# A change to a kernel

A Trainium2 kernel in raw Bass. Each change is traced through the code before it is run; then its result is given, and at the end why.

## The inputs

From the reference program:

~~~python
kernel_name = 'mk_flamingo_gated_d1_seqx_r2_8d81c7'
~~~

The reference program's inputs, by name, type and shape:

~~~text
x: float32 [8, 512, 512]
ctx_1024: float32 [8, 512, 512]
mask_BxS2_ik0: int32 [8, 512]
g_xattn: float32 [1]
g_ffn: float32 [1]
L0_xattn_gamma: float32 [512]
L0_xattn_ctx_gamma: float32 [512]
L0_xattn_Wq: float32 [512, 1024]
L0_xattn_Wkv: float32 [512, 128]
L0_xattn_Wout: float32 [1024, 512]
L0_xattn_Wff1: float32 [512, 4096]
L0_xattn_Wff2: float32 [2048, 512]
L0_ffn_slot_query: float32 [1, 16, 512]
L0_ffn_d_Wq: float32 [512, 512]
L0_ffn_d_Wk: float32 [512, 512]
L0_ffn_d_Wv: float32 [512, 512]
L0_ffn_d_Wo: float32 [512, 512]
L0_ffn_d_bq: float32 [512]
L0_ffn_d_bk: float32 [512]
L0_ffn_d_bv: float32 [512]
L0_ffn_d_bo: float32 [512]
L0_ffn_c_Wq: float32 [512, 512]
L0_ffn_c_Wk: float32 [512, 512]
L0_ffn_c_Wv: float32 [512, 512]
L0_ffn_c_Wo: float32 [512, 512]
L0_ffn_c_bq: float32 [512]
L0_ffn_c_bk: float32 [512]
L0_ffn_c_bv: float32 [512]
L0_ffn_c_bo: float32 [512]
L0_ffn_e_ln_g: float32 [16, 512]
L0_ffn_e_ln_b: float32 [16, 512]
L0_ffn_e_W1: float32 [16, 512, 2048]
L0_ffn_e_b1: float32 [16, 2048]
L0_ffn_e_Wg: float32 [16, 512, 2048]
L0_ffn_e_bg: float32 [16, 2048]
L0_ffn_e_W2: float32 [16, 2048, 512]
L0_ffn_e_b2: float32 [16, 512]
~~~

## The kernel

This version passes the check below. Parts that the changes do not touch are left out, as marked.

~~~python
import concourse.bass as bass
from concourse import mybir
from contextlib import ExitStack
F32 = mybir.dt.float32
F32R = mybir.dt.float32r
I32 = mybir.dt.int32
ALU = mybir.AluOpType
ACT = mybir.ActivationFunctionType
AX = mybir.AxisListType
P = 128
B, S, D = 8, 512, 512
KT = D // P
TT = S // P
# ... lines 14 to 21 left out
def plain(ap):
    return ap.bitcast(F32)
# ... lines 24 to 26 left out
class Memory:
    def __init__(self, nc, stage, whole, taken=None):
        self.nc, self.stage, self.whole, self.taken = nc, stage, whole, taken
    def sbuf(self, name, shape, dtype=F32):
        return self.stage.enter_context(self.nc.sbuf_tensor(name, shape, dtype))
    def bank(self, name):
        return self.stage.enter_context(self.nc.psum_tensor(name, [P, 512], F32))
    def sem(self, name):
        if self.taken is None:
            return self.whole.enter_context(self.nc.semaphore(name))
        self.taken.append(self.nc.alloc_semaphore(name=name))
        return self.taken[-1]
def rows_mean_var(nc, stats, mean, var, half):
# ... lines 40 to 42 left out
    v.tensor_tensor(mean, col(1), col(4), ALU.add)
    v.tensor_tensor(var, col(2), col(5), ALU.add)
    v.drain()
    v.tensor_scalar(mean, mean, 0.5, None, ALU.mult)
# ... lines 47 to 81 left out
def cross_attention(nc, whole, taken, I, ident, gates, many, first, x1_d, xnT_d, t_d, PIECES):
    with ExitStack() as stage:
        mem = Memory(nc, stage, whole, taken)
        pair_bank = lambda name: stage.enter_context(nc.psum_tensor(name, [P, 2, 512], F32))
        x_v = I["x"].rearrange("b (t p) d -> b p t d", p=P)
# ... lines 87 to 102 left out
        ROWS = TT + 1
        stats = mem.sbuf("stats", [P, ROWS, 6])
        mv = mem.sbuf("mean_var", [P, ROWS, 2])
        spread, rstd = (mem.sbuf(n, [P, ROWS]) for n in ("spread", "rstd"))
        mean = lambda n: mv[:, n, 0:1]
        xin = mem.sbuf("xin", [P, TT, D])
# ... lines 109 to 149 left out
        x_in, c_in, mask_in, masks_in = (mem.sem(n) for n in ("x_in", "c_in", "mask_in", "masks_in"))
# ... lines 151 to 153 left out
        x1_out = whole.enter_context(nc.semaphore("x1_out"))
# ... lines 155 to 159 left out
        g_ready, g_free = mem.sem("g_ready"), mem.sem("g_free")
# ... lines 161 to 183 left out
        with nc.Block() as block:
            @block.sync
            def _(sp):
# ... lines 187 to 198 left out
                def following(b):
                    if b + 1 < B:
                        sp.wait_ge(g_ready, turned("x", b, KT - 1))
                        sp.dma_start(xin[:, :, :], x_v[b + 1]).then_inc(x_in, 16)
                    if b + 1 < B:
                        sp.wait_ge(g_ready, turned("c", b, 0))
# ... lines 205 to 210 left out
                for t in range(TT):
                    sp.dma_start(xin[:, t, :], x_v[0][:, t, :]).then_inc(first_in[t // 2], 16)
# ... lines 213 to 229 left out
                for b in range(B):
                    if b:
                        sp.wait_ge(x1_out, b * (TT * 16))
                    for t in range(TT):
                        sp.dma_start(x_rows[:, t, :], x_v[b][:, t, :]).then_inc(xres_in, 16)
# ... lines 235 to 245 left out
                    if b == late:
                        sp.wait_ge(g_ready, len(order))
# ... lines 248 to 256 left out
            def _(pe):
# ... lines 258 to 261 left out
                def turn_first():
                    for t in range(TT):
                        pe.wait_ge(x_normed, t + 1)
                        for k in range(KT):
                            last = nc.tensor.transpose(bank_of("x", 0, k)[:, t * P:(t + 1) * P], xin[:, t, k * P:(k + 1) * P], ident[:, :])
                            if t == TT - 1:
                                last.then_inc(g_ready, 1)
                def turn_x(b, k):
# ... lines 270 to 272 left out
                    for t in range(TT):
                        last = nc.tensor.transpose(bank[:, t * P:(t + 1) * P], xin[:, t, k * P:(k + 1) * P], ident[:, :])
                    last.then_inc(g_ready, 1)
                def turn_context(b):
                    pe.wait_ge(c_normed, b + 1)
                    bank = claim("c", b, 0)
                    for k in range(KT):
                        last = nc.tensor.transpose(bank[:, k * P:(k + 1) * P], craw[:, k * P:(k + 1) * P], ident[:, :])
                    last.then_inc(g_ready, 1)
                def keys_values(b):
# ... lines 283 to 296 left out
                    last.then_inc(g_ready, 1)
                def queries(b, i):
# ... lines 299 to 312 left out
                    last.then_inc(g_ready, 1)
# ... lines 314 to 329 left out
                def turn_maxima(b):
# ... lines 331 to 333 left out
                    for t in range(TT):
                        last = nc.tensor.transpose(OB[0:MC, 0, t * P:(t + 1) * P], m_rows[:, t, :], ident[:, :])
# ... lines 336 to 388 left out
                nc.tensor.transpose(OB[:, 0, 0:B * TT], bias_rows, ident[0:B * TT, 0:B * TT])
                nc.tensor.matmul(OB[0:1, 1, 0:B * TT], live_col, ident[0:B * TT, 0:B * TT], start=True, stop=True).then_inc(flags_turned, 1)
# ... lines 391 to 450 left out
            def _(act):
                def high_x(b, k):
                    if k == 0 and b:
                        act.wait_ge(xnT_out, b * 32)
                    act.wait_ge(g_ready, turned("x", b, k))
                    nc.scalar.activation(nT_hi[:, k, :], bank_of("x", b, k)[:, :], ACT.Copy, scale=gam[:, 0, k:k + 1]).then_inc(x_hi_done, 1)
                def high_context(b):
                    act.wait_ge(g_ready, turned("c", b, 0))
                    nc.scalar.copy(two(cT_hi[:, :, :]), bank_of("c", b, 0)[:, :]).then_inc(c_hi_done, 1)
                def high_queries(b, i):
                    act.wait_ge(g_ready, turned("q", b, i))
                    nc.scalar.activation(q_hi[:, i, :], bank_of("q", b, i)[:, :], ACT.Copy, scale=q_scale).then_inc(q_hi_done, 1)
                def deviations(n):
# ... lines 464 to 467 left out
                    nc.scalar.activation(rstd[:, rows], spread[:, rows], ACT.Exp, scale=-0.5).then_inc(rstd_ready, 1)
# ... lines 469 to 492 left out
                def high_wq(k):
                    act.wait_ge(wq_in[k], 16)
                    nc.scalar.copy(wq_hi[:, k, :], raw_wq[k]).then_inc(wq_hi_done, 1)
# ... lines 496 to 538 left out
            def _(pool):
                nc.gpsimd.memset(ident[:, :], 0.0)
                nc.gpsimd.drain()
                nc.gpsimd.affine_select(out=ident[:, :], in_=ident[:, :], compare_op=ALU.not_equal, fill=1.0,
# ... lines 543 to 552 left out
                def norm(n):
                    src = craw[:, :] if n == 0 else xin[:, n - 1, :]
                    last = nc.gpsimd.tensor_scalar(src, src, mean(n), rstd[:, n:n + 1], ALU.subtract, ALU.mult)
                    if n == 0:
                        last.then_inc(c_normed, 1)
                    if n == ROWS - 1:
                        last.then_inc(x_normed, 1)
# ... lines 560 to 566 left out
                for n in range(1, ROWS):
                    norm(n)
                pool.wait_ge(rstd_ready, 4)
                norm(0)
                for j in range(1, HP // 2):
                    split_wo(j)
                for b in range(B):
                    for i in range(HP):
                        if b + 2 < B:
# ... lines 576 to 578 left out
                            for n in rows:
                                norm(n)
# ... lines 581 to 594 left out
            def _(dve):
                def row_stats(b, rows):
                    for n in rows:
# ... lines 598 to 601 left out
                        elif n == 1:
                            dve.wait_ge(x_in, b * 16)
                        nc.vector.bn_stats(stats[:, n, :], craw[:, :] if n == 0 else xin[:, n - 1, :])
# ... lines 605 to 633 left out
                def keys_values(b):
                    dve.wait_ge(g_ready, turned("kv", b, 0))
# ... lines 636 to 688 left out
                nc.vector.tensor_scalar(minus[:, :], ident[:, :], -1.0, None, ALU.mult)
# ... lines 690 to 710 left out
                for t in range(TT):
                    nc.vector.tensor_scalar(xin[:, t, :], xin[:, t, :], mean(1 + t), rstd[:, 1 + t:2 + t], ALU.subtract, ALU.mult).then_inc(x_normed, 1)
# ... lines 713 to 736 left out
                nc.vector.tensor_scalar(craw[:, :], craw[:, :], mean(0), rstd[:, 0:1], ALU.subtract, ALU.mult).then_inc(c_normed, 1)
# ... lines 738 to 804 left out
def several_blocks(nc, whole, taken, I, ident, gates, many, x1_d):
    with ExitStack() as stage:
        mem = Memory(nc, stage, whole, taken)
        x_v = I["x"].rearrange("b (t p) d -> b p t d", p=P)
# ... lines 809 to 823 left out
        mean, var, spread, rstd = (mem.sbuf(f"all_{n}", [P, 2 * TT]) for n in ("mean", "var", "spread", "rstd"))
# ... lines 825 to 832 left out
        bank = [mem.bank(f"all_bank{i}") for i in range(8)]
        weights_in, rows_in, x1_out = (mem.sem(f"all_{n}") for n in ("weights_in", "rows_in", "x1_out"))
# ... lines 835 to 844 left out
        with nc.Block() as block:
            @block.sync
            def _(sp):
                with sp.If(sp.value_load(many[0:1, 0:1], min_val=0, max_val=1) == 1):
# ... lines 849 to 855 left out
                    with sp.Fori(0, B) as b:
                        sp.dma_start(rows[:, 0:TT, :], of(c_v, b)).then_inc(rows_in, 16)
                        sp.dma_start(rows[:, TT:2 * TT, :], of(x_v, b)).then_inc(rows_in, 16)
                        sp.dma_start(x_rows[:, :, :], of(x_v, b)).then_inc(rows_in, 16)
                        sp.dma_start(mask_i, mask[bass.ds(b, 1), :]).then_inc(rows_in, 16)
# ... lines 861 to 864 left out
            def _(pe):
                with pe.If(pe.value_load(many[0:1, 0:1], min_val=0, max_val=1) == 1):
                    pe.wait_ge(weights_in, 96)
                    with pe.Fori(0, B) as b:
                        D, A = b * DVE_N, b * ACT_N
                        after(pe, dve_step, D + 2)
                        for n in range(2):
                            for k in range(KT):
                                for t in range(TT):
                                    last = nc.tensor.transpose(bank[n * KT + k][:, t * P:(t + 1) * P], rows[:, n * TT + t, k * P:(k + 1) * P], ident[:, :])
# ... lines 875 to 889 left out
                        for n, (i, odd, t) in enumerate(turns):
# ... lines 891 to 896 left out
                            for j in range(TT):
                                last = nc.tensor.transpose(bank[1][:, j * P:(j + 1) * P], prob[:, j * P:(j + 1) * P], ident[:, :])
# ... lines 899 to 910 left out
            def _(act):
                with act.If(act.value_load(many[0:1, 0:1], min_val=0, max_val=1) == 1):
                    act.wait_ge(weights_in, 96)
                    with act.Fori(0, B) as b:
                        D, T = b * DVE_N, b * PE_N
# ... lines 916 to 930 left out
            def _(dve):
                with dve.If(dve.value_load(many[0:1, 0:1], min_val=0, max_val=1) == 1):
                    nc.vector.memset(ones[:, :], 1.0)
                    dve.wait_ge(weights_in, 96)
                    with dve.Fori(0, B) as b:
                        T, A = b * PE_N, b * ACT_N
                        after(dve, rows_in, b * 64 + 64)
# ... lines 938 to 941 left out
                        rows_mean_var(nc, stats[:, :, :], mean[:, :], var[:, :], spread[:, :])
# ... lines 943 to 945 left out
                        nc.vector.reciprocal(rstd[:, :], spread[:, :])
                        nc.vector.drain()
                        for n in range(2 * TT):
                            last = nc.vector.tensor_scalar(rows[:, n, :], rows[:, n, :], mean[:, n:n + 1], rstd[:, n:n + 1], ALU.subtract, ALU.mult)
# ... lines 950 to 979 left out
class FirstGroup:
    def __init__(self, nc, whole, plan, I, xnT_d):
        self.nc, self.I, self.xnT_d = nc, I, xnT_d
# ... lines 983 to 996 left out
    def high_parts(self, act):
        act.wait_ge(self.raw_in, 32)
        for raw, hi, lo in self.places():
            self.nc.scalar.copy(hi, raw).then_inc(self.a_hi, 1)
# ... lines 1001 to 1004 left out
def feed_forward(nc, whole, I, gates, early, turned_place, x_stats, load_slot, x1_begun, x1_d, xnT_d, t_d, made_pieces):
    with ExitStack() as stage:
        mem = Memory(nc, stage, whole)
        x_v = x1_d.rearrange("b (t p) d -> b p t d", p=P)
# ... lines 1009 to 1040 left out
        x_in, x_out = ([mem.sem(f"ff_x_{n}{i}") for i in range(2)] for n in ("in", "out"))
# ... lines 1042 to 1065 left out
        def sync(sp, slot):
# ... lines 1067 to 1085 left out
            def load_x(pair, i):
                sp.dma_start(xs[i][:, :, :], x_v[2 * pair + i]).then_inc(x_in[i], 16)
            def store_x(pair, i):
                sp.wait_ge(down_taken, chunk_over(pair * CHUNKS + CHUNKS - 1) - (TT if i == 0 else 0))
                sp.dma_start(x_v[2 * pair + i], xs[i][:, :, :]).then_inc(x_out[i], 16)
# ... lines 1091 to 1289 left out
        def scalar(act, slot):
            def high_a(f):
# ... lines 1292 to 1296 left out
                nc.scalar.copy(hi[:, 0, 0:2, :].rearrange("p i n -> p (i n)"), raw[:, 0, :]).then_inc(a_hi, 1)
                nc.scalar.copy(hi[:, 0, 6, :], raw[:, 1, HK:]).then_inc(a_hi, 1)
                if f < PLAIN:
                    nc.scalar.copy(a21[:, f, 0, :], raw[:, 1, 0:HK]).then_inc(a_hi, 1)
            def high_s(f):
                act.wait_ge(s_made, step_of[f])
                nc.scalar.copy(w1_of(f)[:, 0, 2:6, :].rearrange("p i n -> p (i n)"), s_sums[:, :]).then_inc(s_hi, 1)
            def high_w2(f):
# ... lines 1305 to 1310 left out
                nc.scalar.copy(w2[f % 4][:, 0, :], raw2[f % 2][:, :]).then_inc(w2_hi, 1)
# ... lines 1312 to 1325 left out
            def high_u(n, i):
# ... lines 1327 to 1329 left out
                nc.scalar.copy(u[n % 4][:, i, 0, :], (first, second)[i][n % 2][:, :]).then_inc(u_hi, 1)
            def keep_p1(n):
                act.wait_ge(product[A11_B11], seven(n))
                act.wait_ge(u_made, 2 * (n - 2) + 2)
                nc.scalar.copy(gate0[n % 2][:, :], up_bank(n, A11_B11)[:, :]).then_inc(p1_kept, 1)
# ... lines 1335 to 1442 left out
        def vector(dve, slot):
# ... lines 1444 to 1494 left out
            def residual(g, tiles):
                pair = g // CHUNKS
                for t in tiles:
                    i, m = t // TT, g * TILES + t
                    if g % CHUNKS == 0 and t % TT == 0:
                        dve.wait_ge(x_in[i], 16 * (pair + 1))
# ... lines 1501 to 1558 left out
def slot_places(nc, stack, low_bytes):
    sbuf = lambda name, shape: stack.enter_context(nc.sbuf_tensor(name, shape, F32))
    w = {n: sbuf(f"d_w{n}", [P, KT, D]) for n in "ovkq"}
    sbuf("to_slot_rows", [P, (low_bytes - 4 * (B * TT * 6 + 4 * KT * D)) // 4 + 2 * KT * HS + 2 * KT * D])
    xin = sbuf("y_xin", [P, TT, D])
# ... lines 1564 to 1566 left out
    return w, xin, vectors
def load_slot_vectors(sp, I, vectors, small_in):
    sp.dma_start(vectors["sq"][:, :], I["L0_ffn_slot_query"].rearrange("o s d -> (o s) d")).then_inc(small_in, 16)
    for n in "kq":
        sp.dma_start(vectors[f"{n}_col"][:, :], I[f"L0_ffn_d_b{n}"].rearrange("(k p) -> p k", p=P), allow_slow_non_contiguous=True).then_inc(small_in, 16)
class SlotSteps:
    def __init__(self, second_rows, turn_weights, make_queries, make_products, turn_first_rows, first_copies, first_statistics, keep_queries, keep_products, keep_first_rows):
        self.second_rows = second_rows
        self.turn_weights, self.make_queries, self.make_products, self.turn_first_rows = turn_weights, make_queries, make_products, turn_first_rows
        self.first_copies, self.first_statistics = first_copies, first_statistics
        self.keep_queries, self.keep_products, self.keep_first_rows = keep_queries, keep_products, keep_first_rows
def slot_attention(nc, whole, I, ident, x_stats, slot_w, weights_in, wo_in, xin, x_in, vectors, small_in, ff, x1_stored, ff_down, low_bytes, o2T, hT, x1_d, yT_d):
    with ExitStack() as stage:
        mem = Memory(nc, stage, whole)
        x_v = x1_d.rearrange("b (t p) d -> b p t d", p=P)
        CH = P // SD
        with ExitStack() as after_prelude:
            over = Memory(nc, after_prelude, whole)
            over.sbuf("values_out_weights_place", [P, 2, KT, D])
            e_gain, e_shift, h_in, o1 = (over.sbuf(n, [P, D]) for n in ("e_gain", "e_shift", "h_in", "o1"))
            oT = over.sbuf("oT_s", [P, KT, P])
            b2 = over.sbuf("e_b2_rows", [E, D])
            bo_rows = over.sbuf("bo_rows", [P, D])
        mem.sbuf("slot_weights_place", [P, 4, KT, D])
        every = mem.sbuf("every", [NS, P])
        mean, var, rstd, half = (mem.sbuf(f"y_{n}", [P, B * TT]) for n in ("mean", "var", "rstd", "half"))
        columns = mem.sbuf("slot_columns", [P, 32])
        shift, top, nb, total, mv, *inv = (columns[:, 2 * i:2 * i + 2] for i in (0, 1, 2, 3, 5, 4, 10))
        last_rstd, spare_col = columns[:, 22:23], columns[:, 30:31]
        sd, bv_col, stat1 = columns[:, 12:13], columns[:, 16:16 + KT], columns[:, 24:30]
        used = 4 * (B * TT * 6 + 4 * KT * D + P + 4 * B * TT + 32)
        second_pT = [mem.sbuf(f"pT_{part}_even", [P, TT, HS], F32R) for part in ("hi", "lo")]
        mem.sbuf("slot_filler", [P, (low_bytes - used) // 4 - 2 * TT * HS])
        with nc.sbuf_tensor("e_w1_0", [P, KT, FF], F32) as first_w1:
# ... lines 1601 to 1607 stand in the diff
        yn = [mem.sbuf(f"yn_{part}", [P, 2, TT, D], F32R) for part in ("hi", "lo")]
        with nc.sbuf_tensor("e_w2_0", [P, FF // P, D], F32) as first_w2:
            pass
        yT = [mem.sbuf(f"yT_{part}", [P, KT, S], F32R) for part in ("hi", "lo")]
        pT = [second_pT, [mem.sbuf(f"pT_{part}_odd", [P, TT, HS], F32R) for part in ("hi", "lo")]]
        prob = mem.sbuf("d_prob", [P, 2, S])
        z = mem.sbuf("z", [P, 2, D])
        zT = mem.sbuf("zT", [P, KT, SH, B, NS])
        with nc.sbuf_tensor("e_w2_1", [P, FF // P, D], F32) as second_w2:
            pass
        wq, wk, wv, wo = (slot_w[n] for n in "qkvo")
        sq, bk_col, bq_col = (vectors[n] for n in ("sq", "k_col", "q_col"))
        down_ready, down_taken, all_tiles = ff_down
        mem.sbuf("vectors_place", [P, 18 * 256 + 576 + D + 2 * 8])
        own_rows = mem.sbuf("own_rows", [P, CH])
        sqT = mem.sbuf("sqT", [P, KT, NS])
        qT = mem.sbuf("qT", [P, KT, NS])
        q_diag = mem.sbuf("q_diag", [P, KT, CH, NS])
        G = [mem.bank(f"slot_general{i}") for i in range(6)]
# ... lines 1627 to 1632 stand in the diff
        built, copied, kept = (mem.sem(f"d_{n}") for n in ("built_by_pe", "copied_by_act", "kept_by_dve"))
        BUILT = {what: n + 1 for n, what in enumerate(
            ["slot_queries_turned", *(f"w_turned{c}" for c in range(KT)), "q", *(f"A{g}" for g in range(CH)), "shift", "slots_out", "o", "o2_turned", "h_turned"])}
        COPIED = {what: n + 1 for n, what in enumerate(["first_rstd", *(f"wkT{c}" for c in range(KT)), *(f"A_hi{g}" for g in range(CH)), "other_rstd", "last_rstd"])}
        KEPT = {what: n + 1 for n, what in enumerate(
            ["first_variances", "sqT", "qT", "q_diag", *(f"A_lo{g}" for g in range(CH)), "shift", "other_variances", "oT", "o1", "last_variance", "h_in"])}
        order = [("y", 0, k) for k in range(KT)]
        for b in range(B):
            order += [("zt", b - 2, i) for i in range(2)] if b >= 2 else []
            order += [("z", b - 1, 0)] if b >= 1 else []
            order += [("y", b + 1, k) for k in range(KT)] if b + 1 < B else []
            order += [("p", b, i) for i in range(2)]
            order += [("z", b - 1, 1)] if b >= 1 else []
        order += [("zt", B - 2, i) for i in range(2)] + [("z", B - 1, i) for i in range(2)] + [("zt", B - 1, i) for i in range(2)]
        use = {what: n for n, what in enumerate(order)}
        bank_at = lambda n: n % len(G)
        bank_of = lambda *what: G[bank_at(use[what])]
        done = lambda *what: use[what] + 1
        splits = [what for what in order if what[0] in "yp"]
        split_done = {what: n + 1 for n, what in enumerate(splits)}
        heads = lambda t, g: t.rearrange("p k (c g s) -> p g k c s", c=KT, g=CH)[:, g]
        small = lambda bank: bank[:, 0:KT * KT * NS].rearrange("p (k c s) -> p k c s", k=KT, c=KT)
# ... lines 1655 to 1663 stand in the diff
                sp.wait_ge(g_hi, split_done["y", b, KT - 1])
                sp.dma_start(yT_d[0][b], plain(yT[0][:, :, :])).then_inc(yT_out[0], 16)
                sp.wait_ge(g_free, done("y", b, KT - 1))
                sp.dma_start(yT_d[1][b], plain(yT[1][:, :, :])).then_inc(yT_out[1], 16)
            x_out, all_stores = x1_stored
            keep(0)
            sp.dma_start(bv_col[:, :], I["L0_ffn_d_bv"].rearrange("(k p) -> p k", p=P), allow_slow_non_contiguous=True).then_inc(gains_in, 16)
            for i in range(2):
# ... lines 1672 to 1678 stand in the diff
                if b < 4:
                    load_w2_part(sp, second_w2, I["L0_ffn_e_W2"][1], b, w2_in[1])
                if b == 5:
                    sp.dma_start(b2[:, :], I["L0_ffn_e_b2"]).then_inc(gains_in, 16)
                    sp.dma_start(bo_rows[:, :], I["L0_ffn_d_bo"].unsqueeze(0).to_broadcast([P, D])).then_inc(gains_in, 16)
                    for n in range(B):
                        sp.dma_start(o1[n * NS:(n + 1) * NS, :], I["L0_ffn_slot_query"].rearrange("o s d -> (o s) d")).then_inc(gains_in, 16)
                if b == 6:
                    for n in range(B):
                        sp.dma_start(e_gain[n * NS:(n + 1) * NS, :], I["L0_ffn_e_ln_g"]).then_inc(gains_in, 16)
                        sp.dma_start(e_shift[n * NS:(n + 1) * NS, :], I["L0_ffn_e_ln_b"]).then_inc(gains_in, 16)
            sp.wait_ge(yn_lo_done, B)
            sp.wait_ge(scored, B * 2)
            load_w1(sp, first_w1, I["L0_ffn_e_W1"][0], w1_in[0])
            sp.wait_ge(g_ready, done("z", B - 1, 1))
            load_w1(sp, first_wg, I["L0_ffn_e_Wg"][0], wg_in[0])
            for part in range(2):
                sp.wait_ge(yT_out[part], B * 16)
            sp.wait_ge(g_ready, len(order))
            load_w2(sp, first_w2, I["L0_ffn_e_W2"][0], w2_in[0])
        def claim(pe, *what):
            n = use[what]
            if n >= len(G):
                pe.wait_ge(g_free, n - len(G) + 1)
            elif bank_at(n) < CH:
                pe.wait_ge(kept, KEPT[f"A_lo{bank_at(n)}"])
            else:
                pe.wait_ge(kept, KEPT["shift"])
            return bank_of(*what)
        def turn_rows(pe, b):
            pe.wait_ge(y_ready, b + 1)
# ... lines 1710 to 1716 stand in the diff
            for k in range(KT):
                last = nc.tensor.transpose(G[4][:, k * NS:(k + 1) * NS], sq[:, k * P:(k + 1) * P], ident[0:NS, 0:NS])
            last.then_inc(built, 1)
            pe.wait_ge(weights_in, 32)
            for c in range(KT):
                for k in range(KT):
                    last = nc.tensor.transpose(G[c][:, k * P:(k + 1) * P], wk[:, k, c * P:(c + 1) * P], ident[:, :])
                last.then_inc(built, 1)
        def make_queries(pe):
            pe.wait_ge(kept, KEPT["sqT"])
            for c in range(KT):
                for k in range(KT):
                    last = nc.tensor.matmul(G[5][:, c * NS:(c + 1) * NS], wq[:, k, c * P:(c + 1) * P], sqT[:, k, :], start=k == 0, stop=k == KT - 1)
            last.then_inc(built, 1)
        def make_products(pe):
            pe.wait_ge(copied, COPIED[f"wkT{KT - 1}"])
            pe.wait_ge(kept, KEPT["qT"])
            for c in range(KT):
                for k in range(KT):
                    for g in range(CH):
                        rows = slice(g * SD, (g + 1) * SD)
                        at = (k * KT + c) * NS
                        last = nc.tensor.matmul(G[g][:, at:at + NS], wkT[rows, c, k * P:(k + 1) * P], qT[rows, c, :], start=True, stop=True)
                        if c == KT - 1 and k == KT - 1:
                            last.then_inc(built, 1)
            pe.wait_ge(kept, KEPT["q_diag"])
            for c in range(KT):
                at = (c % 2) * CH * NS
                last = nc.tensor.matmul(G[4][at:at + CH * NS, c // 2:c // 2 + 1], q_diag[:, c, :, :].rearrange("p g s -> p (g s)"), bk_col[:, c:c + 1], start=True, stop=True)
            last.then_inc(built, 1)
        def turn_first_rows(pe):
            turn_rows(pe, 0)
        def tensor(pe):
            def score(b):
                pe.wait_ge(g_free, done("y", b, KT - 1))
# ... lines 1752 to 1762 left out
            def turn_probs(b):
                pe.wait_ge(exps, (b + 1) * 2)
                for j in range(2):
                    bank = claim(pe, "p", b, j)
                    for t in range(2):
                        for i in range(2):
                            tok = (2 * j + t) * P
                            last = nc.tensor.transpose(bank[:, t * HS + i * P:t * HS + (i + 1) * P], prob[:, i, tok:tok + P], ident[:, :])
                    last.then_inc(g_ready, 1)
            def sums(b, i):
                pe.wait_ge(g_free, done("p", b, 1))
                pe.wait_ge(yn_lo_done, b + 1)
                bank = claim(pe, "z", b, i)
                n = 0
                for t in range(TT):
                    for a, m in products([x[:, t, i * P:(i + 1) * P] for x in pT[b % 2]], [x[:, b % 2] for x in yn]):
                        last = nc.tensor.matmul(bank[:, :], a, m[:, t, :], start=n == 0, stop=n == 3 * TT - 1)
                        n += 1
                last.then_inc(g_ready, 1)
            def turn_sums(b):
                pe.wait_ge(g_free, done("z", b, 1))
                for j in range(2):
                    bank = claim(pe, "zt", b, j)
                    for k in range(2):
                        for i in range(2):
                            d = (2 * j + k) * P
                            last = nc.tensor.transpose(bank[:, k * HS + i * P:k * HS + (i + 1) * P], z[:, i, d:d + P], ident[:, :])
                    last.then_inc(g_ready, 1)
# ... lines 1791 to 1813 left out
            last.then_inc(built, 1)
            pe.wait_ge(kept, KEPT["oT"])
            for k in range(KT):
                last = nc.tensor.matmul(G[2][:, :], oT[:, k, :], wo[:, k, :], start=k == 0, stop=k == KT - 1)
            last.then_inc(built, 1)
            pe.wait_ge(gains_in, (3 * B + 3) * 16)
            pe.wait_ge(kept, KEPT["o1"])
            for k in range(KT):
                nc.tensor.matmul(G[1][:, k * P:(k + 1) * P], o1[:, k * P:(k + 1) * P], ident[:, :], start=True, stop=False)
                last = nc.tensor.matmul(G[1][:, k * P:(k + 1) * P], b2[:, k * P:(k + 1) * P], every[:, :], start=False, stop=True)
            last.then_inc(built, 1)
            pe.wait_ge(kept, KEPT["h_in"])
            for k in range(KT):
                last = nc.tensor.transpose(G[3][:, k * P:(k + 1) * P], h_in[:, :].rearrange("r (p k) -> r k p", k=KT)[:, k, :], ident[:, :])
            last.then_inc(built, 1)
        def first_copies(act):
            nc.scalar.preload_act_table_set("natural_log_exp_and_others")
            act.wait_ge(kept, KEPT["first_variances"])
            nc.scalar.activation(rstd[:, 0:EARLY], var[:, 0:EARLY], ACT.Ln)
            act.drain()
            nc.scalar.activation(rstd[:, 0:EARLY], rstd[:, 0:EARLY], ACT.Exp, scale=-0.5).then_inc(copied, 1)
            for c in range(KT):
                act.wait_ge(built, BUILT[f"w_turned{c}"])
                nc.scalar.copy(wkT[:, c, :], G[c][:, :]).then_inc(copied, 1)
            for g in range(CH):
                act.wait_ge(built, BUILT[f"A{g}"])
                nc.scalar.copy(heads(A[0], g), small(G[g])).then_inc(copied, 1)
            row_copies(act, 0)
        def row_copies(act, b):
            if b:
                act.wait_ge(yT_out[0], b * 16)
                act.wait_ge(scored, b * 2)
            for k in range(KT):
                act.wait_ge(g_ready, done("y", b, k))
                nc.scalar.copy(yT[0][:, k, :], bank_of("y", b, k)[:, :]).then_inc(g_hi, 1)
        def scalar(act):
            def values(b):
# ... lines 1851 to 1857 stand in the diff
                    nc.scalar.copy(flat(pT[b % 2][0], i), bank_of("p", b, i)[:, :]).then_inc(g_hi, 1)
            def exp(b):
                act.wait_ge(nb_ready, b + 1)
                for i in range(2):
                    nc.scalar.activation(prob[:, i, :], SC[i][:, :], ACT.Exp, bias=nb[:, i:i + 1], accum_out=total[:, i:i + 1]).then_inc(exps, 1)
            act.wait_ge(down_ready, all_tiles)
            values(0)
            act.wait_ge(kept, KEPT["other_variances"])
            nc.scalar.activation(rstd[:, EARLY:], var[:, EARLY:], ACT.Ln)
            act.drain()
            nc.scalar.activation(rstd[:, EARLY:], rstd[:, EARLY:], ACT.Exp, scale=-0.5).then_inc(copied, 1)
            for b in range(B):
                if b:
                    values(b)
                exp(b)
                if b + 1 < B:
                    row_copies(act, b + 1)
                probs(b)
            act.wait_ge(kept, KEPT["last_variance"])
            nc.scalar.activation(last_rstd, sd, ACT.Ln)
            act.drain()
            nc.scalar.activation(last_rstd, last_rstd, ACT.Exp, scale=-0.5).then_inc(copied, 1)
            act.wait_ge(built, BUILT["o2_turned"])
            nc.scalar.copy(o2T[:, :, :].rearrange("p k n -> p (k n)"), G[1][:, :])
# ... lines 1882 to 1888 stand in the diff
            part = slice(first, last)
            rows_mean_var(nc, x_stats[:, part, :], mean[:, part], var[:, part], half[:, part])
            nc.vector.tensor_scalar(var[:, part], var[:, part], EPS, None, ALU.add).then_inc(kept, 1)
        def refine(r, variance, scratch):
            nc.vector.tensor_tensor(scratch, variance, r, ALU.mult)
            nc.vector.drain()
            nc.vector.tensor_tensor(scratch, scratch, r, ALU.mult)
            nc.vector.drain()
            nc.vector.tensor_scalar(scratch, scratch, -0.5, 1.5, ALU.mult, ALU.add)
            nc.vector.drain()
# ... lines 1899 to 1910 stand in the diff
                dve.wait_ge(yT_out[1], b * 16)
            for k in range(KT):
                dve.wait_ge(g_hi, split_done["y", b, k])
                nc.vector.tensor_tensor(yT[1][:, k, :], bank_of("y", b, k)[:, :], plain(yT[0][:, k, :]), ALU.subtract).then_inc(g_free, 1)
        def first_statistics(dve):
            nc.vector.tensor_reduce(own_rows[:, :], ident[:, :].rearrange("p (g r) -> p g r", g=CH), AX.X, ALU.add)
            nc.vector.tensor_copy(every[:, :].rearrange("p (b s) -> p b s", b=B), ident[0:NS, 0:NS].unsqueeze(1).to_broadcast([NS, B, NS]))
            statistics(0, EARLY)
            dve.wait_ge(built, BUILT["slot_queries_turned"])
            nc.vector.tensor_copy(sqT[:, :, :].rearrange("p k s -> p (k s)"), G[4][:, 0:KT * NS]).then_inc(kept, 1)
        def keep_queries(dve):
            dve.wait_ge(built, BUILT["q"])
            for c in range(KT):
                last = nc.vector.tensor_scalar(qT[:, c, :], G[5][:, c * NS:(c + 1) * NS], bq_col[:, c:c + 1], SD ** -0.5, ALU.add, ALU.mult)
            last.then_inc(kept, 1)
            nc.vector.drain()
            nc.vector.tensor_tensor(q_diag[:, :, :, :], qT[:, :, :].unsqueeze(2).to_broadcast([P, KT, CH, NS]),
                                    own_rows[:, :].unsqueeze(1).unsqueeze(3).to_broadcast([P, KT, CH, NS]), ALU.mult).then_inc(kept, 1)
            dve.wait_ge(copied, COPIED["first_rstd"])
            refine(rstd[:, 0:EARLY], var[:, 0:EARLY], half[:, 0:EARLY])
            norm(dve, 0)
        def keep_products(dve):
            for g in range(CH):
                dve.wait_ge(copied, COPIED[f"A_hi{g}"])
                nc.vector.tensor_tensor(heads(A[1], g), small(G[g]), plain(heads(A[0], g)), ALU.subtract).then_inc(kept, 1)
            dve.wait_ge(built, BUILT["shift"])
            nc.vector.tensor_copy(shift, G[4][:, 0:2]).then_inc(kept, 1)
        def keep_first_rows(dve):
            row_lows(dve, 0)
        def vector(dve):
            def prob_lows(b):
                for i in range(2):
                    dve.wait_ge(g_hi, split_done["p", b, i])
                    nc.vector.tensor_tensor(flat(pT[b % 2][1], i), bank_of("p", b, i)[:, :], plain(flat(pT[b % 2][0], i)), ALU.subtract).then_inc(g_free, 1)
            def maxima(b):
                for i in range(2):
                    dve.wait_ge(scored, b * 2 + i + 1)
                    nc.vector.tensor_reduce(top[:, i:i + 1], SC[i][:, :], AX.X, ALU.max)
                nc.vector.drain()
                nc.vector.tensor_tensor(top, top, shift, ALU.add)
                nc.vector.drain()
                nc.vector.tensor_tensor(nb, shift, top, ALU.subtract).then_inc(nb_ready, 1)
            def inverse(b):
                dve.wait_ge(exps, (b + 1) * 2)
                nc.vector.reciprocal(inv[b % 2], total)
                nc.vector.drain()
            def sums(b, i):
                dve.wait_ge(g_ready, done("z", b, i))
                nc.vector.tensor_scalar(z[:, i, :], bank_of("z", b, i)[:, :], inv[b % 2][:, i:i + 1], None, ALU.mult).then_inc(g_free, 1)
            def turned_sums(b):
# ... lines 1961 to 1973 stand in the diff
                if b >= 1:
                    sums(b - 1, 0)
                if b + 1 < B:
                    row_lows(dve, b + 1)
                prob_lows(b)
                if b >= 1:
                    sums(b - 1, 1)
                inverse(b)
            turned_sums(B - 2)
            for i in range(2):
                sums(B - 1, i)
            turned_sums(B - 1)
            dve.wait_ge(gains_in, (3 * B + 3) * 16)
            dve.wait_ge(built, BUILT["slots_out"])
            nc.vector.tensor_tensor(oT[:, :, :], G[0][:, :].rearrange("p (k n) -> p k n", k=KT),
                                    bv_col.unsqueeze(2).to_broadcast([P, KT, P]), ALU.add).then_inc(kept, 1)
            dve.wait_ge(yn_lo_done, B + 1)
            dve.wait_ge(built, BUILT["o"])
            nc.vector.tensor_tensor(o1[:, :], G[2][:, :], o1[:, :], ALU.add).then_inc(kept, 1)
            nc.vector.drain()
            nc.vector.bn_stats(stat1, o1[:, :])
            nc.vector.drain()
            nc.vector.bn_aggr(mv, stat1)
            nc.vector.drain()
            nc.vector.tensor_scalar(sd, mv[:, 1:2], EPS, None, ALU.add).then_inc(kept, 1)
            nc.vector.scalar_tensor_tensor(h_in[:, :], o1[:, :], mv[:, 0:1], e_gain[:, :], ALU.subtract, ALU.mult)
            nc.vector.drain()
            dve.wait_ge(copied, COPIED["last_rstd"])
            refine(last_rstd, sd, spare_col)
            nc.vector.scalar_tensor_tensor(h_in[:, :], h_in[:, :], last_rstd, e_shift[:, :], ALU.mult, ALU.add).then_inc(kept, 1)
            dve.wait_ge(built, BUILT["h_turned"])
            for k in range(KT):
                nc.vector.tensor_copy(hT[:, k, :, :], G[3][:, k * P:(k + 1) * P].rearrange("p (b e) -> p e b", e=E))
        steps = SlotSteps(second_rows, turn_weights, make_queries, make_products, turn_first_rows, first_copies, first_statistics, keep_queries, keep_products, keep_first_rows)
# ... lines 2008 to 2042 left out
def experts(nc, whole, I, ident, hT, o2T, early_w, w1_in, wg_in, w2_in):
    with ExitStack() as stage:
        mem = Memory(nc, stage, whole)
# ... lines 2046 to 2078 left out
        h_ready, u_ready, g_ready, u_taken, g_taken, turned, pre_ready, silu_ready, ug_ready = (
            mem.sem(f"e_{n}") for n in ("h_ready", "u_ready", "g_ready", "u_taken", "g_taken", "turned", "pre_ready",
# ... lines 2081 to 2100 left out
        with nc.Block() as block:
            @block.sync
            def _(sp):
# ... lines 2104 to 2108 left out
                with sp.Fori(1, E // 2) as turn:
                    for i in range(2):
# ... lines 2111 to 2113 left out
                        sp.wait_ge(g_ready, turn * 2 + (i - 1))
                        load_w1(sp, wg[i], of(I["L0_ffn_e_Wg"], e), wg_in[i])
                sp.wait_ge(g_ready, E - 1)
# ... lines 2117 to 2133 left out
            def _(pe):
                def grow(e, i):
                    pe.wait_ge(h_ready, e + 1)
                    for bank, w, arrival, taken, ready in ((UP[0], w1[i], w1_in[i], u_taken, u_ready), (UP[1], wg[i], wg_in[i], g_taken, g_ready)):
# ... lines 2138 to 2143 left out
                def turn(e):
                    pe.wait_ge(pre_ready, e)
                    for n, taken in enumerate((u_taken, g_taken)):
                        pe.wait_ge(taken, e + 1)
                        for j in range(J):
                            last = nc.tensor.transpose(TB[n][:, j * P:(j + 1) * P], rows[n][:, j:C:J], ident[:, :])
# ... lines 2150 to 2169 left out
                def start(e, i):
                    grow(e, i)
                    pe.wait_ge(bias_in, 32)
                    for n in range(2):
                        for f, at in enumerate(block_at):
                            last = nc.tensor.transpose(TB[n][:, f * E:(f + 1) * E], bias_rows[n][:, at], ident[0:E, 0:E])
# ... lines 2176 to 2178 left out
                def finish(e, i):
                    pe.wait_ge(wq_in, 16)
                    for c in range(KT):
                        for k in range(KT):
                            last = nc.tensor.transpose(WB[c][:, k * P:(k + 1) * P], lent[:, 0, k, c * P:(c + 1) * P], ident[:, :])
# ... lines 2184 to 2195 left out
            def _(act):
                def start(e, i):
                    act.wait_ge(u_ready, e + 1)
                    act.wait_ge(ug_ready, e)
                    nc.scalar.copy(rows[0][:, :], UP[0][:, :]).then_inc(u_taken, 1)
                def finish(e, i):
                    act.wait_ge(down_ready, e + 1)
                    act.wait_ge(folded, e)
                    nc.scalar.copy(y_parts[:, :], YB[:, :]).then_inc(parts_taken, 1)
# ... lines 2205 to 2227 left out
            def _(dve):
# ... lines 2229 to 2231 left out
                def start(e, i):
                    dve.wait_ge(g_ready, e + 1)
# ... lines 2234 to 2261 left out
                nc.vector.tensor_tensor(fold[:, :], ident[:, 0:B], ident[:, QW:QW + B], ALU.add)
                for q in range(2, Q):
                    nc.vector.drain()
                    last = nc.vector.tensor_tensor(fold[:, :], fold[:, :], ident[:, q * QW:q * QW + B], ALU.add)
# ... lines 2266 to 2277 left out
def token_attention(nc, whole, I, ident, gates, low_bytes, early_weights, o2T, bo_place, x1_d, yT_d, out):
    lent, wo, wqT, bias, wk_in, wv_in, wo_in, c_small_in = early_weights
    wk, wv = (lent[:, i, :, :] for i in (1, 2))
    with ExitStack() as stage:
        mem = Memory(nc, stage, whole)
        HT = HS // P
        CH = P // SD
        x_v = x1_d.rearrange("b (t p) d -> b p t d", p=P)
# ... lines 2286 to 2319 left out
        yT_in, x_in, x_out = ([mem.sem(f"c_{n}{i}") for i in range(2)] for n in ("yT_in", "x_in", "x_out"))
# ... lines 2321 to 2353 left out
        with nc.Block() as block:
            @block.sync
            def _(sp):
# ... lines 2357 to 2359 left out
                def load_x(b):
                    sp.dma_start(xs[b % 2][:, :, :], x_v[b]).then_inc(x_in[b % 2], 16)
# ... lines 2362 to 2389 left out
            def _(pe):
# ... lines 2391 to 2428 left out
                def turn(b):
# ... lines 2430 to 2437 left out
                    for j in range(PB):
                        pe.wait_ge(probs_ready, b * PB + j + 1)
                        for t in range(2):
                            for r in range(HT):
                                at = (t * HT + r) * P
                                last = nc.tensor.transpose(turned_bank(b, j)[:, at:at + P], prob[b % 2][:, j, t, r * P:(r + 1) * P], ident[:, :])
# ... lines 2444 to 2503 left out
            def _(act):
# ... lines 2505 to 2508 left out
                def split(b):
# ... lines 2510 to 2513 left out
                    for j in range(PB):
                        act.wait_ge(turned, b * PB + j + 1)
                        nc.scalar.copy(values_of(b)[0][:, j].rearrange("p t r n -> p (t r n)"), turned_bank(b, j)[:, :]).then_inc(p_hi, 1)
                def values(b):
                    for t in range(HT):
                        act.wait_ge(w_ready, made("vw", b, t))
                        nc.scalar.copy(vw_place(b, t)[0], of_bank("vw", b, t)[:, :]).then_inc(w_hi, 1)
                    if b >= TT:
                        act.wait_ge(w_lo_pool, b - TT + 1)
                    nc.scalar.copy(raw[:, b % TT, :], of_bank("vw", b, 1)[:, :]).then_inc(w_raw, 1)
                nc.scalar.preload_act_table_set("exp_and_others")
                for g in range(2, CH):
                    act.wait_ge(w_ready, made("bk", g))
                    nc.scalar.copy(to_heads(bias_k[:, :, :], g), of_heads(of_bank("bk", g))).then_inc(copied, 1)
                for k in range(KT):
                    for g in range(CH):
                        act.wait_ge(w_ready, made("wk", k, g))
                        nc.scalar.copy(wk_place(k, g)[0], of_heads(of_bank("wk", k, g))).then_inc(w_hi, 1)
                act.wait_ge(c_small_in, 96)
                act.wait_ge(w_ready, made("v"))
                nc.scalar.copy(bo_rows, bo).then_inc(w_hi, 1)
# ... lines 2535 to 2560 left out
            def _(dve):
# ... lines 2562 to 2587 left out
                def add_to_x(b):
                    dve.wait_ge(x_in[b % 2], arrived(b, 16))
# ... lines 2590 to 2602 left out
                nc.vector.tensor_reduce(own_rows[:, :], ident[:, :].rearrange("p (g r) -> p g r", g=CH), AX.X, ALU.add)
                nc.vector.drain()
                nc.vector.tensor_tensor(odd_rows[:, :], own_rows[:, 0:2], own_rows[:, 2:4], ALU.add)
                nc.vector.tensor_tensor(first_head[:, 0:NS], ident[0:HALF, 0:1].to_broadcast([HALF, NS]), ident[0:HALF, SD:SD + 1].to_broadcast([HALF, NS]), ALU.add)
                nc.vector.tensor_tensor(first_head[:, NS:2 * NS], ident[0:HALF, HALF:HALF + NS], ident[0:HALF, HALF:HALF + NS], ALU.subtract)
# ... lines 2608 to 2643 left out
def gated_block(nc, I, out):
# ... lines 2645 to 2649 left out
    with ExitStack() as whole:
        sbuf = lambda stack, name, shape: stack.enter_context(nc.sbuf_tensor(name, shape, F32))
        ident, gates = sbuf(whole, "ident", [P, P]), sbuf(whole, "gates", [P, 2])
# ... lines 2653 to 2667 left out
        x1_begun = cross_attention(nc, whole, taken, I, ident, gates, many, first, x1_d, xnT_d, t_d, made_pieces)
        several_blocks(nc, whole, taken, I, ident, gates, many, x1_d)
# ... lines 2670 to 2674 left out
        with ExitStack() as until_experts:
            hT = sbuf(until_experts, "hT", [P, KT, E, B])
            with ExitStack() as until_slots:
# ... lines 2678 to 2689 left out
                early_w, w1_in, wg_in, w2_in = slot_attention(nc, whole, I, ident, x_stats, slot_w, slot_w_in, slot_wo_in, slot_x, slot_x_in, slot_vectors, slot_small_in,
                                                              ff, x1_stored, ff_down, expert_low_bytes(), o2T, hT, x1_d, xnT_d)
            early_weights = experts(nc, whole, I, ident, hT, o2T, early_w, w1_in, wg_in, w2_in)
        token_attention(nc, whole, I, ident, gates, 4 * KT * E * B + expert_low_bytes(), early_weights, o2T, bo_place, x1_d, xnT_d, out)
# ... lines 2694 to 2702 left out
    arrays, I = {}, {}
# ... lines 2704 to 2706 left out
        I[name] = nc.dram_tensor(f"in_{name}", a.shape, mybir.dt.from_np(a.dtype), kind="ExternalInput").ap()
# ... lines 2708 to 2710 left out
~~~

## The check

Each version is built for the chip and then run in the instruction-level simulator with its race detector on. The run must end, and the outputs must be finite and agree with the reference within bounds. A version can fail by a data race, a semaphore race, a deadlock, NaN or inf, wrong values, a read of memory that it has not written, or a refusal by the build. The simulator fills memory that was never written with NaN and refuses most reads of bytes that still belong to an earlier tile. The race detector takes semaphore waits and drains, with what follows from them, as order. Queue order serves between TensorE's matmuls and transposes, except in the row-tile case below; on another engine it does not order a compute instruction's write after an earlier compute instruction's read, whatever the distance. It also counts as data races, when nothing orders them, two engines on one PSUM bank and 32-partition quadrant, reads included; two matmuls from different row tiles of one tiling mode into one bank and quadrant; and two Pool instructions in which different Q7 cores both read or both write the same 16 partitions, the cores being counted from each operand's start partition. A wait on an engine's compute instruction covers its earlier compute instructions. Most reads of SBUF or PSUM bytes last written under another tensor's name are refused, padding included.

## Change 1, to the kernel above

~~~diff
--- before.py
+++ after.py
@@ -1601,7 +1601,7 @@
             pass
         A = [mem.sbuf(f"A_{part}", [P, KT, HS], F32R) for part in ("hi", "lo")]
         wkT = mem.sbuf("wkT", [P, KT, D])
-        y = mem.sbuf("y", [P, TT, D])
+        y = [xin, mem.sbuf("y_odd", [P, TT, D])]
         mem.sbuf("y_xin_place", [P, TT, D])
         with nc.sbuf_tensor("e_wg_0", [P, KT, FF], F32) as first_wg:
             pass
@@ -1627,6 +1627,7 @@
         SC = [mem.bank(f"slot_scores{i}") for i in range(2)]
         w1_in, wg_in, w2_in = ([mem.sem(f"e_{n}_in{i}") for i in range(2)] for n in ("w1", "wg", "w2"))
         gains_in = mem.sem("d_gains_in")
+        rows_in = [x_in, mem.sem("d_odd_rows_in")]
         y_ready, yn_hi_done, yn_lo_done, *yT_out = (mem.sem(f"d_{n}") for n in ("y_ready", "yn_hi", "yn_lo", "yT_hi_out", "yT_lo_out"))
         g_ready, g_hi, g_free = (mem.sem(f"d_{n}") for n in ("g_ready", "g_hi", "g_free"))
         scored, nb_ready, exps = (mem.sem(f"d_{n}") for n in ("scored", "nb_ready", "exps"))
@@ -1655,9 +1656,9 @@
         flat = lambda t, i: t[:, 2 * i:2 * i + 2, :].rearrange("p t n -> p (t n)")
         EARLY = 2 * TT
         def load_rows(sp, b):
-            sp.dma_start(xin[:, :, :], x_v[b]).then_inc(x_in, 16)
+            sp.dma_start(y[b % 2][:, :, :], x_v[b]).then_inc(rows_in[b % 2], 16)
         def second_rows(sp):
-            sp.wait_ge(y_ready, 1)
+            sp.wait_ge(built, BUILT["q"])
             load_rows(sp, 1)
         def sync(sp):
             def keep(b):
@@ -1672,7 +1673,8 @@
                 sp.wait_ge(x_out[i], all_stores)
             for b in range(B):
                 if b + 2 < B:
-                    sp.wait_ge(y_ready, b + 2)
+                    sp.wait_ge(yn_lo_done, b + 1)
+                    sp.wait_ge(g_ready, done("y", b, KT - 1))
                     load_rows(sp, b + 2)
                 if b + 1 < B:
                     keep(b + 1)
@@ -1710,7 +1712,7 @@
             for k in range(KT):
                 bank = claim(pe, "y", b, k)
                 for t in range(TT):
-                    last = nc.tensor.transpose(bank[:, t * P:(t + 1) * P], y[:, t, k * P:(k + 1) * P], ident[:, :])
+                    last = nc.tensor.transpose(bank[:, t * P:(t + 1) * P], y[b % 2][:, t, k * P:(k + 1) * P], ident[:, :])
                 last.then_inc(g_ready, 1)
         def turn_weights(pe):
             pe.wait_ge(small_in, 48)
@@ -1851,7 +1853,7 @@
                 act.wait_ge(y_ready, b + 1)
                 if b >= 2:
                     act.wait_ge(g_ready, done("z", b - 2, 1))
-                nc.scalar.copy(yn[0][:, b % 2], y[:, :, :]).then_inc(yn_hi_done, 1)
+                nc.scalar.copy(yn[0][:, b % 2], y[b % 2][:, :, :]).then_inc(yn_hi_done, 1)
             def probs(b):
                 for i in range(2):
                     act.wait_ge(g_ready, done("p", b, i))
@@ -1882,7 +1884,7 @@
         def gpsimd(pool):
             for b in range(B):
                 pool.wait_ge(yn_hi_done, b + 1)
-                nc.gpsimd.tensor_tensor(yn[1][:, b % 2], y[:, :, :], plain(yn[0][:, b % 2]), ALU.subtract).then_inc(yn_lo_done, 1)
+                nc.gpsimd.tensor_tensor(yn[1][:, b % 2], y[b % 2][:, :, :], plain(yn[0][:, b % 2]), ALU.subtract).then_inc(yn_lo_done, 1)
             pool.wait_ge(gains_in, (3 * B + 3) * 16)
             nc.gpsimd.tensor_tensor(o1[:, :], o1[:, :], bo_rows[:, :], ALU.add).then_inc(yn_lo_done, 1)
         def statistics(first, last):
@@ -1899,12 +1901,10 @@
             nc.vector.tensor_tensor(r, r, scratch, ALU.mult)
             nc.vector.drain()
         def norm(dve, b):
-            dve.wait_ge(x_in, b * 16 + 16)
-            if b:
-                dve.wait_ge(yn_lo_done, b)
+            dve.wait_ge(rows_in[b % 2], (b // 2 + 1) * 16)
             for t in range(TT):
                 n = b * TT + t
-                last = nc.vector.tensor_scalar(y[:, t, :], xin[:, t, :], mean[:, n:n + 1], rstd[:, n:n + 1], ALU.subtract, ALU.mult)
+                last = nc.vector.tensor_scalar(y[b % 2][:, t, :], y[b % 2][:, t, :], mean[:, n:n + 1], rstd[:, n:n + 1], ALU.subtract, ALU.mult)
             last.then_inc(y_ready, 1)
         def row_lows(dve, b):
             if b:
@@ -1961,13 +1961,14 @@
                 for j in range(2):
                     dve.wait_ge(g_ready, done("zt", b, j))
                     nc.vector.tensor_copy(zT[:, 2 * j:2 * j + 2, :, b, :], bank_of("zt", b, j)[:, :].rearrange("p (k h s) -> p k h s", k=2, h=SH)).then_inc(g_free, 1)
+            norm(dve, 1)
             statistics(EARLY, B * TT)
             for b in range(B):
                 maxima(b)
                 if b == 0:
                     dve.wait_ge(copied, COPIED["other_rstd"])
                     refine(rstd[:, EARLY:], var[:, EARLY:], half[:, EARLY:])
-                if b + 1 < B:
+                if 1 <= b < B - 1:
                     norm(dve, b + 1)
                 if b >= 2:
                     turned_sums(b - 2)
~~~

### Trace

1. The diff, hunk by hunk.
 - The tensor `y` `[P, TT, D]` becomes `y = [xin, y_odd]`. `y_odd` has the same shape and the same allocation position; `y_xin_place` stays.
 - A new semaphore `d_odd_rows_in`; `rows_in = [x_in, new]`.
 - `load_rows` writes `y[b % 2]` and increments `rows_in[b % 2]`. `second_rows` waits on `built` for `"q"` instead of `y_ready` 1.
 - The SP loop waits on `yn_lo_done` b+1 and on `g_ready` for y of b, instead of `y_ready` b+2.
 - The transposes, the ACT copy and the Pool subtract read `y[b % 2]`.
 - `norm` works in place, with new wait counts and without `yn_lo_done`.
 - `norm(dve, 1)` moves ahead of `statistics(EARLY, ...)`; the loop then covers b = 1..6.

2. Space and names. `y_odd` takes the 8 KiB per partition that `y` took (4·512·4), so no later offset moves. The even rows live in `xin` itself, allocated by `slot_places` as `y_xin` and filled by DMA under that name. `y_odd` is filled by DMA under its own name before `norm(dve, 1)` reads it. No read crosses names. `norm`'s in-place `tensor_scalar` has one SBUF tensor input and [P,1] scalars, which VectorE takes. Pool still sees only SBUF.

3. Arrival counts. Even rows: row 0 brings `x_in` to 16 (the old `norm(dve, 0)` waited for 16), and rows 2, 4, 6 bring 32, 48, 64. The wait `(b // 2 + 1) * 16` gives 16, 32, 48, 64. Odd rows 1, 3, 5, 7 give 16, 32, 48, 64 on the new semaphore. Could two loads on one semaphore overlap and satisfy a wait early? Load b+2 is issued after `yn_lo_done` reaches b+1, which follows `norm(b)` and hence its wait on load b. At most one load per semaphore is in flight, so each 16 belongs to one DMA, which is what the Trainium skill's DMA page asks of a semaphore (one per in-flight slot).

4. Overwriting a buffer. Readers of the normalised row b in `y[b % 2]` are PE, ACT and Pool; DVE normalises it in place.
 - Pool: `yn_lo_done` b+1 is raised by the Pool subtract of row b.
 - ACT: Pool waits `yn_hi_done, b + 1`, so ACT's copy is behind that.
 - PE: `sp.wait_ge(g_ready, done("y", b, KT - 1))` covers the four banks' transposes, since only PE raises `g_ready`, in the order of `order`.
 - DVE: `y_ready` b+1 precedes ACT's read.
 
 For b = 0, row 2 enters `xin` after `yn_lo_done` 1 and `g_ready` 4. For b = 5, row 7 enters `y_odd` after `yn_lo_done` 6 and the transposes of row 5. For b = 6 and 7 nothing is loaded. All readers are covered.

5. The removed `yn_lo_done, b` wait in `norm`. Did it order anything else on DVE? `norm(b+1)` now writes the other buffer, whose previous row b−1 is covered through `rows_in`, as in step 4. `prob_lows` overwrites `pT[b % 2][1]`, read by PE's `sums(b-2)`; DVE waited for `done("z", b-2, 1)` in its own `sums`. `row_lows(b+1)` overwrites `yT[1]`; `maxima(b)` waited for `scored` up to 2b+2, and `yT_out[1]` covers the store. `z` is covered by the `zt` waits in `turned_sums`. Nothing in these lines hung on the removed wait.

6. `norm(dve, 1)` moved up. It needs `mean` and `rstd` columns 4 to 7. EARLY is 8, so `statistics(0, EARLY)` and the first refinement cover them; `refine` ends in a `drain`, and `keep_queries` refines before `norm(dve, 0)`. The moved call therefore does not need the second half of the statistics. The loop then calls `norm` for b+1 = 2..7 after `refine(rstd[:, EARLY:])` at b = 0. Rows 0 to 7 are each normalised once, and `y_ready` still counts 1..8.

7. Deadlock on the new waits. `BUILT["q"]` is 6: slot queries, four weight turns, then q. That PE work needs `sqT` and the weights, neither of which needs row 1. The old wait, `y_ready` 1, came after q too, so SP is released no later.
 - SP b = 0: `yn_lo_done` 1 needs ACT `values(0)` and Pool, which need `norm(0)`. Load 2 goes out; `keep(1)` needs row 1's copies, hence `norm(1)`, hence load 1, already issued.
 - SP b = 1: `yn_lo_done` 2 needs `values(1)`, which stands after `probs(0)`; the p banks do not need row 2. Load 3 goes out, then `keep(2)` needs `norm(2)`, whose load 2 is out.
 - SP b = 2: `yn_lo_done` 3 needs `values(2)`, which needs `done("z", 0, 1)`, issued in PE's order after y of row 2 and p of row 1; row 2 is loaded. Load 4 follows.
 - SP b = 5: load 7 needs `values(5)`, which needs z of row 3; no row beyond 6 is required.
 
 DVE `norm(3)` at b = 2 needs load 3, given at SP b = 1 before `keep(2)`. No cycle appears.

8. Earliest write to `y_odd`. Formerly DVE wrote this place after `built` q and `copied` first_rstd; now SP's DMA writes it after `built` q only. Could an earlier tenant in the feed-forward still be live? `to_slot_rows` contains `2 * KT * HS + 2 * KT * D` words at its end, which are `A`, `wkT` and `y`, between the slot weights and `xin`. Its neighbour `wkT` is written by ACT after `built` w_turned, also during the feed-forward. The `built` count covers PE, and through `KEPT["sqT"]` the earlier DVE work. The layout lines of the feed-forward are left out; nothing printed puts a live tensor there.

9. DRAM side. Row 1 of `x1_d` is stored with `x_out[1]`. The old `y_ready` wait was not a wait on that store either, as far as the printed lines go; the SP lines ahead of the call are left out. Rows 2 and up are loaded after the SP waits `x_out[i], all_stores`.

10. Later tenants. `load_w1` into `first_w1` lies over this region. It waits `yn_lo_done` B and `scored` 16, and PE's last scores follow the row-7 transposes and their splits. Both new buffers are finished by then. The loads over the old key and query weights at b = 5 and 6 follow PE's early reads by far, with SP now holding PE counts.

11. Weighing. No fault follows from the printed lines. One more semaphore against the 256 on the core, of which some are reserved, cannot be totalled here. The riskiest new access is the DMA of row b+2 into a buffer that three engines read; `sp.wait_ge(yn_lo_done, b + 1)` together with the `g_ready` wait closes it. What remains is the earlier DMA of row 1 during the feed-forward, where a race would be the likely failure. The forecast is a pass.

Verdict before the run: it passes the check (chance of passing: 80 in 100).

### Result

The version passed the check.

## Why change 1 passed

A near version failed with a semaphore race:

~~~text
SemaphoreRace: DVE (I-22216) waits for semaphore $107 slot_x_in >= 48, which can be met by SP (I-11644) (incremented it to 48) and also by SP (I-11652) (incremented it to 64): on hardware the wait may pass after either.
~~~

From that version to this one:

~~~diff
--- before.py
+++ after.py
@@ -1628,4 +1628,5 @@
         w1_in, wg_in, w2_in = ([mem.sem(f"e_{n}_in{i}") for i in range(2)] for n in ("w1", "wg", "w2"))
         gains_in = mem.sem("d_gains_in")
+        rows_in = [x_in, mem.sem("d_odd_rows_in")]
         y_ready, yn_hi_done, yn_lo_done, *yT_out = (mem.sem(f"d_{n}") for n in ("y_ready", "yn_hi", "yn_lo", "yT_hi_out", "yT_lo_out"))
         g_ready, g_hi, g_free = (mem.sem(f"d_{n}") for n in ("g_ready", "g_hi", "g_free"))
@@ -1656,5 +1657,5 @@
         EARLY = 2 * TT
         def load_rows(sp, b):
-            sp.dma_start(y[b % 2][:, :, :], x_v[b]).then_inc(x_in, 16)
+            sp.dma_start(y[b % 2][:, :, :], x_v[b]).then_inc(rows_in[b % 2], 16)
         def second_rows(sp):
             sp.wait_ge(built, BUILT["q"])
@@ -1901,5 +1902,5 @@
             nc.vector.drain()
         def norm(dve, b):
-            dve.wait_ge(x_in, b * 16 + 16)
+            dve.wait_ge(rows_in[b % 2], (b // 2 + 1) * 16)
             for t in range(TT):
                 n = b * TT + t
~~~

The easiest place to break is the arrival count of the row loads. With two buffers, the load of row 3 is issued after `yn_lo_done` 2 and `done("y", 1, KT - 1)`. Both need row 1 normalised; neither needs `norm(2)` to have passed its wait for row 2. The loads of rows 2 and 3 can therefore be in flight together.

In the near version both raised `x_in`, and `norm(2)` waited `b * 16 + 16` = 48. The message names that wait, met by an SP increment to 48 or one to 64; the two are likely the loads of rows 2 and 3. The Trainium skill's DMA page says why this is real: a DMA's 16 increments come from engines that finish independently, so a later DMA can fill the count before an earlier one has landed. It asks for one semaphore per in-flight slot.

The version that passed has `rows_in = [x_in, mem.sem("d_odd_rows_in")]`, increments `rows_in[b % 2]` and waits `(b // 2 + 1) * 16`. On each semaphore, load b+2 is issued only after `yn_lo_done` b+1, which follows `norm(b)` and its wait for load b. Each 16 then belongs to one load, which is the rule that decides the case.

On a chip. No chip run of this version is shown, and a pass in the simulator leaves that open.

The trace in hindsight. The forecast was right, and step 3 decided it: it asked whether two loads on one semaphore could overlap and closed that with `yn_lo_done` b+1, which is the fault of the near version. Recounted: even rows wait for 16, 32, 48, 64, odd rows the same; `BUILT["q"]` is 6; row 1 uses columns 4 to 7. Steps 8 and 9 rest on left-out feed-forward lines; the pass settles, for the simulator, the earlier write to `y_odd` and the load of row 1. Step 11's untotalled semaphore count is settled for the build.

To carry over. When one buffer becomes two and loads may run ahead, check whether two DMAs on one semaphore can be in flight before the wait for the first has passed; a separate semaphore per buffer, with counts recomputed per buffer, closes it here.
